# A change to a kernel

A Trainium2 kernel in raw Bass. Each change is traced through the code before it is run; then its result is given, and at the end why.

## The inputs

The reference program's inputs, by name, type and shape:

~~~text
x: float32 [128, 64, 256]
adj: int32 [128, 64, 64]
L0_gnn_W_proj: float32 [256, 256]
L0_gnn_W_att: float32 [8, 64]
L0_gnn_b_att: float32 [8]
L1_gnn_attn_w: float32 [3, 512]
L1_gnn_attn_b: float32 [3]
L1_gnn_W1: float32 [3, 256, 1024]
L1_gnn_b1: float32 [3, 1024]
L1_gnn_W2: float32 [3, 1024, 256]
L1_gnn_b2: float32 [3, 256]
L1_gnn_g1: float32 [3, 256]
L1_gnn_beta1: float32 [3, 256]
L1_gnn_g2: float32 [3, 256]
L1_gnn_beta2: float32 [3, 256]
~~~

## The kernel

This version passes the check below. Parts that the changes do not touch are left out, as marked.

~~~python
from contextlib import ExitStack
import concourse.bass as bass
from concourse import mybir
F32 = mybir.dt.float32
F32R = mybir.dt.float32r
I32 = mybir.dt.int32
ALU = mybir.AluOpType
ACT = mybir.ActivationFunctionType
AX = mybir.AxisListType.X
P = 128
NEG = -1e30
SLOPE = 0.2
# ... lines 13 to 20 left out
class Steps:
    def __init__(self, eng, sem, per):
        self.eng, self.sem, self.per, self.base, self.k = eng, sem, per, 0, 0
# ... lines 24 to 29 left out
    def done(self, instruction):
# ... lines 31 to 34 left out
def graph_net(nc, x, adj, w_proj, w_att, b_att, attn_w, attn_b, w1, b1, w2, b2, g1, beta1, g2, beta2, out):
    B, N, D = x.shape
    H, K2 = w_att.shape
    HK = K2 // 2
    L, _, F = w1.shape
    NT = B * N // P
    GPT = P // N
    KD = D // P
    CF = F // P
    TG = 4
    NG = NT // TG
# ... lines 46 to 48 left out
    SLOTS = L * QG
    WC = D + 2 * H
    HC = HK + 1
    HP = H // 2
# ... lines 53 to 56 left out
    res_d = nc.dram_tensor("first_block_out", (P, NT, D), F32, kind="Internal").ap()
    act_d = nc.dram_tensor("second_block_in", (P, NT, D), F32, kind="Internal").ap()
# ... lines 59 to 61 left out
    with ctx:
        def sb(name, shape, dt=F32, where=None):
            return (where or ctx).enter_context(nc.sbuf_tensor(name, shape, dt))
        def sem(name):
            return ctx.enter_context(nc.semaphore(name))
        bank = [ctx.enter_context(nc.psum_tensor(f"bank{i}", [P, 512], F32)) for i in range(6)]
        heads2 = ctx.enter_context(nc.psum_tensor("bank6_7", [P, 2, 512], F32))
        bank += [heads2[:, 0, :], heads2[:, 1, :]]
        ident = sb("ident", [P, P])
        node_of = sb("node_of", [P, N])
        same_graph = sb("same_graph", [P, P])
        minus_half = sb("minus_half", [P, TG])
# ... lines 74 to 79 stand in the diff
        XR = QG * TG
        xin = sb("xin", [P, XR, D])
        adjin = sb("adjin", [P, XR, N], I32)
        x_cur = xin[:].rearrange("p (g t) d -> p g t d", g=QG)
        adj_raw = adjin[:].rearrange("p (g t) j -> p g t j", g=QG)
# ... lines 85 to 88 left out
        raw = sb("raw_weights", [P, L, KD * F])
        raw_end = raw[:].rearrange("p l f -> p (l f)")
        TP = TG // 2
        def in_raw(at, *shape):
# ... lines 93 to 96 left out
            return raw_end[:, at:at + size].rearrange(f"p ({' '.join(names)}) -> p {' '.join(names)}",
# ... lines 98 to 102 left out
        scored2, leaky2, shifted2 = (in_raw(at, TG, N) for at in (2560, 2816, 3072))
# ... lines 104 to 108 left out
        ve_a, ve_f, ng_a, ng_f = (sb(n, [P, TG]) for n in ("ve_a", "ve_f", "ng_a", "ng_f"))
        rs_a, rs_f, nm_a, nm_f = (sb(n, [P, TG]) for n in ("rs_a", "rs_f", "nm_a", "nm_f"))
        first = ExitStack()
        second = ExitStack()
        with first:
# ... lines 114 to 126 stand in the diff
            hT = sb("hT", [P, 2, D], where=first)
            xh = sb("xh", [P, 4, H, HC], where=first)
            xh_other = sb("xh_other", [P, 4, HP, HC], where=first)
            src_hi, src_lo = (sb(n, [P, 4, H], F32R, where=first) for n in ("src_hi", "src_lo"))
            a_dst = sb("a_dst", [P, 4, H], where=first)
            dst_diag = sb("dst_diag", [P, 2, H, N], where=first)
            no_edge = sb("no_edge", [P, 2, N], F32R, where=first)
            ident_r = sb("ident_r", [P, P], F32R, where=first)
            scored, leaky, shifted = (sb(n, [P, H, N], where=first) for n in ("scored", "leaky", "shifted"))
            top = sb("top", [P, H], where=first)
            weights = sb("weights", [P, HP, 2, N], where=first)
            weights_T = sb("weights_T", [P, 2, HP, P], where=first)
            inv = sb("inv", [P, H], where=first)
            headout = sb("headout", [P, D], where=first)
            x_res = sb("x_res", [P, 8, D], where=first)
            x_act = sb("x_act", [P, 8, D], where=first)
            scratch = x_act[:].rearrange("p a d -> p (a d)")
            watt_row = scratch[:, 0:2 * D].rearrange("p (i h k) -> p i h k", i=2, h=H)
            prod = scratch[:, 2 * D:3 * D].rearrange("p (h k) -> p h k", h=H)
            stats = sb("stats", [P, 2, 6], where=first)
            mv = sb("mv", [P, 4, 2, 2], where=first)
            vare, neg, rstd, nmr = (sb(n, [P, 4, 2], where=first) for n in ("vare", "neg", "rstd", "nmr"))
            q_own, q_own_sp, q_ld, q_ne = sem("q_paused"), sem("q_sync_paused"), sem("tiles_loaded"), sem("q_no_edge")
            q_s0, q_s1, q_vs, q_vh = sem("q_stats_in"), sem("q_stats_result"), sem("q_score_steps"), sem("q_heads_steps")
            q_st = sem("first_stored")
            q_zero = sem("first_filled")
            q_mv, q_rs, q_nmr, q_h = sem("q_mean_var"), sem("q_rstd"), sem("q_shift"), sem("q_h")
            q_tr, q_hT = sem("q_h_turned"), sem("q_hT_kept")
            q_xp, q_xh, q_asd, q_diag = sem("q_proj"), sem("q_xh"), sem("q_src_dst"), sem("q_diag")
            q_bc, q_d, q_e = sem("q_masked_spread"), sem("q_shifted"), sem("q_weights")
            q_cp, q_identr, q_xs, q_own_pe = sem("q_scores_kept"), sem("q_ident_r"), sem("q_xh_other"), sem("q_tensor_paused")
# ... lines 158 to 164 stand in the diff
                    step(tau, tau)
                with eng.Fori(HEAD // 4, NT // 4) as i:
                    for t in range(4):
                        step(i * 4 + t, t)
                for tau in range(NT, NT + LAG):
                    step(tau, tau)
# ... lines 171 to 178 stand in the diff
                return raw[:].rearrange("p l f -> p (l f)").rearrange("p (n d) -> p n d", d=W2P)[:, tau - HEAD, :]
            def w2_part(w, tau):
                return w.rearrange("p l c d -> p (l c d)").rearrange("p (n d) -> p n d", d=W2P)[:, tau - HEAD, :]
            def counted(S):
                return not isinstance(S, int) or 0 <= S < NT + 9
            def first_sync(sp, tail):
                def load_group(g, part):
                    pause(sp, q_ld, 32 * g, q_own_sp)
                    sp.dma_start(xin[:, part * 4:part * 4 + 4, :], x_v[:, bass.ts(g, 4), :]).then_inc(q_ld, 16)
                    sp.dma_start(adjin[:, part * 4:part * 4 + 4, :], adj_v[:, bass.ts(g, 4), :]).then_inc(q_ld, 16)
                def store_group(g, half):
                    pause(sp, q_res, 4 * g + 4, q_own_sp)
                    pause(sp, q_act, 4 * g + 4, q_own_sp)
                    pause(sp, q_st, 32 * g, q_own_sp)
# ... lines 193 to 210 stand in the diff
                                 row(attn_w.rearrange("l d -> (l d)"), L * 2 * D)).then_inc(s_rows, 16)
                    sp.dma_start(attb_row[:], row(attn_b, L)).then_inc(s_rows, 16)
                def exchange(T, r):
                    pause(sp, q_xh, T + 1, q_own_sp)
# ... lines 215 to 217 left out
                    sp.dma_start(xh_other[N:P, r % 4], xh[0:N, r % 4, HP:H]).then_inc(q_xs, 16)
                def step(tau, t, m):
                    if has(tau - 4):
                        exchange(tau - 4, t - 4)
                    if t % 4 == 3 and (not isinstance(tau, int) or 4 <= m + 2 < NG):
                        pause(sp, q_res, (m - 1) * 4, q_own_sp)
                        load_group(m + 2, (t // 4 + 2) % 4)
                    if t % 4 == 1 and (not isinstance(tau, int) or 0 <= m - 3 < NG):
# ... lines 226 to 228 left out
                with sp.Fori(1, NT // 16 - 1) as i:
                    for t in range(16):
                        step(i * 16 + t, t, i * 4 + t // 4)
                for tau in range(NT - 16, NT + LAG):
                    step(tau, tau, tau // 4)
                    tail(tau)
                for g in range((NT + LAG - 2) // 4 - 2, NG):
# ... lines 236 to 259 stand in the diff
                                    rows = slice(e * N, (e + 1) * N)
                                    value = xh[rows, r % 4, e * HP + p, :] if e == g else xh_other[rows, r % 4, p, :]
                                    mm = pe.matmul(heads2[g * N:(g + 1) * N, e, p * P:p * P + HC],
                                                   weights_T[rows, r % 2, p, g * N:(g + 1) * N], value, start=True, stop=True)
                        mm.then_inc(q_ag, 1)
                    T, r = tau - 2, (t - 2)
                    if has(T):
                        if isinstance(T, int) and T == 0:
                            pe.wait_ge(s_const, 2)
                        pe.wait_ge(q_h, T + 1)
                        at_least(pe, q_hT, T - 1)
                        for k in range(KD):
                            mm = pe.transpose(bank[r % 2][:, k * P:(k + 1) * P], hrelu[:, r % 2, k * P:(k + 1) * P], ident[:])
                        mm.then_inc(q_tr, 1)
                    T, r = tau - 7, (t - 7)
                    if has(T):
                        pe.wait_ge(q_e, T + 1)
                        at_least(pe, q_ev, T)
                        for p in range(HP):
                            mm = pe.transpose(bank[5][:, p * P:(p + 1) * P], weights[:, p].rearrange("p e j -> p (e j)"), ident[:])
                        mm.then_inc(q_wt, 1)
                    T, r = tau - 5, (t - 5)
                    if has(T):
                        if isinstance(T, int) and T == 0:
# ... lines 284 to 286 left out
                        at_least(pe, q_vs, 2 * T - 1)
                        S = bank[4][:].rearrange("p (h j) -> p h j", h=H)
                        pe.matmul(S, ident_r[:], no_edge[:, r % 2].unsqueeze(1).broadcast_to([P, H, N]), start=True, stop=False)
                        pe.wait_ge(q_asd, 3 * T + 3)
                        for a in (src_hi, src_lo):
                            pe.matmul(S, ident_r[:], a[:, r % 4, :].unsqueeze(2).broadcast_to([P, H, N]), start=False, stop=False)
                        pe.wait_ge(q_diag, 2 * T + 2)
                        pe.matmul(bank[4][:], same_graph[:], dst_diag[:, r % 2].rearrange("p h j -> p (h j)"),
                                  start=False, stop=True).then_inc(q_bc, 1)
                    T, r = tau - 3, (t - 3)
                    if has(T):
                        if isinstance(T, int) and T == 0:
                            pe.wait_ge(s_su, 2 * KD * 2)
                        pe.wait_ge(q_hT, T + 1)
                        at_least(pe, q_xh, T - 1)
                        at_least(pe, q_asd, 3 * (T - 1))
                        for k in range(KD):
                            mm = pe.matmul(bank[2 + r % 2][:, 0:WC], hT[:, r % 2, k * P:(k + 1) * P], wcat[:, k, :],
                                           start=(k == 0), stop=(k == KD - 1))
# ... lines 306 to 325 stand in the diff
                        at_least(act, q_ag, T - 3)
                        at_least(act, q_xs, 32 * (T - 3))
                        if isinstance(T, int) and T == 0:
                            act.wait_ge(q_zero, 1)
                        act.copy(xh[:, r % 4, :, 0:HK], bank[2 + r % 2][:, 0:D].rearrange("p (h k) -> p h k", h=H)).then_inc(q_xh, 1)
                    if splits_w2(tau):
                        act.copy(w2_part(w2_hi, tau), raw_part(tau)).then_inc(s_whi, 1)
                    T, r = tau - 2, (t - 2)
                    if has(T):
                        act.wait_ge(q_tr, T + 1)
                        at_least(act, q_xp, T - 1)
                        act.copy(hT[:, r % 2, :], bank[r % 2][:, 0:D]).then_inc(q_hT, 1)
                    T, r = tau - 7, (t - 7)
                    if has(T):
                        act.wait_ge(q_wt, T + 1)
                        at_least(act, q_ag, T - 1)
                        act.copy(weights_T[:, r % 2].rearrange("p h i -> p (h i)"), bank[5][:]).then_inc(q_ev, 1)
                    T, r = tau - 1, (t - 1)
                    if has(T):
                        act.wait_ge(q_nmr, T + 1)
                        at_least(act, q_tr, T - 1)
                        act.activation(hrelu[:, r % 2, :], xin[:, T % XR, :], ACT.Relu,
                                       bias=nmr[:, r % 4, 0:1], scale=rstd[:, r % 4, 0:1]).then_inc(q_h, 1)
                    T = tau - 5
                    if has(T):
                        act.wait_ge(q_bc, T + 1)
                        at_least(act, q_vs, 2 * T - 1)
                        act.copy(scored[:].rearrange("p h j -> p (h j)"), bank[4][:]).then_inc(q_cp, 1)
# ... lines 354 to 360 left out
                    if has(T):
# ... lines 362 to 364 left out
                        act.activation(x_act[:, T % 8, :],
                                       x_res[:, T % 8, :], ACT.Relu,
                                       bias=nmr[:, (r + 1) % 4, 1:2], scale=rstd[:, (r + 1) % 4, 1:2]).then_inc(q_act, 1)
                    if isinstance(tau, int) and tau == HEAD - 1:
                        act.wait_ge(s_w2, 16 * L)
                        act.sem_inc(s_ready, 1)
                steps(act, step, tail)
            def first_gpsimd(pool, tail):
# ... lines 373 to 384 left out
                def step(tau, t):
                    if splits_w2(tau):
                        pool.wait_ge(s_whi, 4 * L + 1 + (tau - HEAD))
                        pool.tensor_tensor(w2_part(w2_lo, tau), raw_part(tau),
                                           w2_part(w2_hi, tau).bitcast(F32), ALU.subtract).then_inc(s_w2lo, 1)
                    S, r = tau, t
                    if counted(S):
# ... lines 392 to 399 stand in the diff
                    T, r = tau - 8, (t - 8)
                    if has(T):
                        pool.wait_ge(q_vh, 2 * T + 2)
                        if r % 4 == 0:
                            at_least(pool, q_st, 8 * (T - 4))
                        pool.tensor_tensor(x_res[:, T % 8, :], headout[:], xin[:, T % XR, :], ALU.add).then_inc(q_res, 1)
                    T, r = tau - 4, (t - 4)
                    if has(T):
                        pool.wait_ge(q_asd, 3 * T + 2)
                        at_least(pool, q_bc, T - 1)
                        for hs in (slice(0, H // 2), slice(H // 2, H)):
                            pool.tensor_tensor(dst_diag[:, r % 2, hs], node_of[:].unsqueeze(1).broadcast_to([P, H // 2, N]),
                                               a_dst[:, r % 4, hs].unsqueeze(2).broadcast_to([P, H // 2, N]),
                                               ALU.mult).then_inc(q_diag, 1)
                    if counted(tau):
                        pool.wait_ge(q_rs, tau + 1)
                        pool.tensor_tensor(nmr[:, t % 4, :], neg[:, t % 4, :], rstd[:, t % 4, :], ALU.mult).then_inc(q_nmr, 1)
                steps(pool, step, tail)
            def first_vector(dve, tail):
# ... lines 419 to 422 left out
                dve.wait_ge(s_cat, 16 * (KD + 2))
                done = 0
                for k in range(KD):
                    for i in range(2):
                        if done:
                            dve.wait_ge(s_su, done)
                        dve.tensor_tensor(prod[:], wcat[:, k, 0:D].rearrange("p (h k) -> p h k", h=H), watt_row[:, i],
                                          ALU.mult).then_inc(s_su, 1)
                        dve.wait_ge(s_su, done + 1)
                        dve.tensor_reduce(wcat[:, k, D + i * H:D + (i + 1) * H], prod[:], AX, ALU.add).then_inc(s_su, 1)
                        done += 2
                dve.memset(xh[:, :, :, HK:HC], 1.0).then_inc(q_zero, 1)
# ... lines 435 to 438 left out
                score = Steps(dve, q_vs, 2)
                heads = Steps(dve, q_vh, 2)
                def step(tau, t):
                    T, r = tau - 4, (t - 4)
                    if has(T):
                        at_least(dve, q_bc, T - 1)
                        dve.tensor_scalar(no_edge[:, r % 2], adjin[:, T % XR, :], 0.0, NEG, ALU.is_le, ALU.mult).then_inc(q_ne, 1)
                    if has(tau):
# ... lines 447 to 456 stand in the diff
                        dve.wait_ge(q_cp, scores + 1)
                        at_least(dve, q_d, scores)
                        score.done(dve.scalar_tensor_tensor(leaky[:], bank[4][:].rearrange("p (h j) -> p h j", h=H), SLOPE,
                                                            scored[:], ALU.mult, ALU.max))
# ... lines 461 to 463 left out
                    if has(scores):
                        score.wait()
                        score.done(dve.tensor_reduce(top[:], leaky[:], AX, ALU.max))
# ... lines 467 to 475 left out
                    if has(T):
                        dve.wait_ge(q_xh, T + 1)
                        at_least(dve, q_bc, T - 3)
                        dve.tensor_copy(src_hi[:, r % 4, :], bank[2 + r % 2][:, D:D + H]).then_inc(q_asd, 1)
                    T = tau - 8
                    if has(T):
# ... lines 482 to 484 left out
                        heads.done(dve.reciprocal(inv[:].unsqueeze(2), G[:, :, HK:HC]))
                    if counted(tau):
                        dve.wait_ge(q_mean, tau + 1)
                        dve.tensor_scalar(neg[:, t % 4].unsqueeze(2), mv[:, t % 4, :, 0:1], -1.0, None, ALU.mult)
                        dve.tensor_scalar(vare[:, t % 4].unsqueeze(2), mv[:, t % 4, :, 1:2], EPS, None, ALU.add).then_inc(q_mv, 1)
                    if has(scores):
                        score.wait()
                        at_least(dve, q_e, scores)
                        dve.tensor_tensor(shifted[:], leaky[:], top[:].unsqueeze(2).broadcast_to([P, H, N]),
                                          ALU.subtract).then_inc(q_d, 1)
                    T = tau - 8
                    if has(T):
                        heads.wait()
                        at_least(dve, q_res, T)
                        heads.done(dve.scalar_tensor_tensor(headout[:].rearrange("p (h k) -> p h k", h=H), G[:, :, 0:HK],
                                                            0.0, inv[:].unsqueeze(2).broadcast_to([P, H, HK]),
                                                            ALU.max, ALU.mult))
                    T, r = tau - 4, (t - 4)
                    if has(T):
                        at_least(dve, q_diag, 2 * (T - 3))
                        if isinstance(T, int) and T == 0:
                            dve.wait_ge(s_batt, 16)
                        X = bank[2 + r % 2]
                        dve.tensor_tensor(a_dst[:, r % 4, :], X[:, D + H:D + 2 * H], batt_row[:], ALU.add).then_inc(q_asd, 1)
# ... lines 509 to 521 stand in the diff
            c1_row, g2_row, beta2_row = (sb(n, [P, L, D], where=second) for n in ("c1_row", "g2_row", "beta2_row"))
            x_fin = sb("x_fin", [P, 2, TG, D], where=second)
            HRING = 3
            hid_hi, hid_lo = (sb(n, [P, HRING, TOK], F32R, where=second) for n in ("hid_hi", "hid_lo"))
            y_tok = sb("y_tok", [P, 2, TG, D], where=second)
            HID, FF = (bank[0], bank[1], bank[4]), (bank[2], bank[3])
            SPREAD = ATT_T = bank[5]
            AGG = NT_B = (bank[6], bank[7])
# ... lines 530 to 544 left out
            s_nT, s_nhi, s_nlo, s_base = sem("nT"), sem("nT_hi_ready"), sem("nT_lo_ready"), sem("base_ready")
            s_b, s_g2, s_c1 = sem("bias_rows_loaded"), sem("g2_rows_loaded"), sem("c1_row_made")
            b2_row = y_tok[:, 0, 0:L, :]
# ... lines 548 to 554 left out
            def first_part_over(eng):
                eng.wait_ge(q_act, NT)
                eng.wait_ge(q_nmr, NT + 9)
                eng.wait_ge(q_vh, 2 * NT)
                eng.wait_ge(q_ag, NT)
                eng.wait_ge(q_st, 32 * NG)
            def layer_group(s):
                return s % SLOTS // QG, s % QG
            def ahead(s, last):
                return [not last or s + n < SLOTS for n in (1, 2, 3)]
            def second_sync(sp):
# ... lines 566 to 572 left out
                def tail(tau):
                    g, at = divmod(tau - (NT - 3), 4)
                    if at == 0 and g >= 0:
                        sp.wait_ge(q_res, NT - XR + TG * (g + 1))
                        load(0, g)
                    if tau == NT + 4:
                        sp.wait_ge(s_w2lo, NT - HEAD)
                        exchange(0, 0)
                        exchange(0, 1)
                def before():
                    first_part_over(sp)
                    with nc.allow_non_contiguous_dma(reason="broadcast rows"):
                        for dst, src, done in ((c1_row[:], beta1, s_b), (b2_row, b2, s_b),
                                               (g2_row[:], g2, s_g2), (beta2_row[:], beta2, s_g2)):
                            sp.dma_start(dst.rearrange("p l d -> p (l d)"),
                                         row(src.rearrange("l d -> (l d)"), L * D)).then_inc(done, 16)
# ... lines 589 to 628 left out
            def second_tensor(pe):
# ... lines 630 to 636 left out
                def turn_attn(V, s):
                    pe.wait_ge(s_at, V + 1)
                    for t in range(TP):
                        mm = pe.transpose(ATT_T[:, t * P:(t + 1) * P], attn[:, t].rearrange("p e j -> p (e j)"), ident[:])
                    mm.then_inc(s_atT, 1)
                def aggregate(V, s):
                    l, q = layer_group(s)
                    pause(pe, s_atk, V + 1, s_own_pe)
                    pause(pe, s_xo, 32 * V + 32, s_own_pe)
                    for t in range(TP):
                        for e in range(2):
                            for g in range(GPT):
                                rows = slice(e * N, (e + 1) * N)
                                value = x_cur[rows, q, e * TP + t, :] if e == g else x_other[rows, s % 2, t, :]
                                mm = pe.matmul(AGG[e][g * N:(g + 1) * N, t * D:(t + 1) * D],
                                               attn_T[rows, t, g * N:(g + 1) * N], value, start=True, stop=True)
                    mm.then_inc(s_agg, 1)
                def turn_n(V, s):
                    for k in range(KD):
                        if k == 0:
                            pe.wait_ge(s_n, TG * (V + 1))
                        for t in range(TG):
                            mm = pe.transpose(NT_B[k][:, t * P:(t + 1) * P], n_tok[:, s % 2, t, k * P:(k + 1) * P], ident[:])
                        mm.then_inc(s_nT, 1)
                def hidden(U, s, c):
                    l, g = layer_group(s)
                    if c == 0:
                        pe.wait_ge(s_nlo, KD * (U + 1))
                    at_least(pe, s_split, CF * U + c - 2)
                    for k in range(KD):
                        for p, (w, a) in enumerate(((w1_hi, nT_hi), (w1_hi, nT_lo), (w1_lo, nT_hi))):
                            mm = pe.matmul(HID[(CF * s + c) % 3][:], w[:, l, k, c * P:(c + 1) * P], a[:, s % 2, k, :],
                                           start=(k == 0 and p == 0), stop=(k == KD - 1 and p == 2))
                    mm.then_inc(s_hid, 1)
                def output(U, s, c):
                    l, g = layer_group(s)
                    r = (CF * s + c) % HRING
                    pe.wait_ge(s_split, CF * U + c + 1)
                    if c == 0:
                        at_least(pe, s_y, TG * U)
                    for t in range(TG):
                        for p, (a, w) in enumerate(((hid_hi, w2_hi), (hid_hi, w2_lo), (hid_lo, w2_hi))):
                            mm = pe.matmul(FF[t // 2][:, (t % 2) * D:(t % 2 + 1) * D], a[:, r, t * P:(t + 1) * P],
# ... lines 680 to 686 stand in the diff
                        spread(0, 0)
                    if tau == NT + 8:
                        turn_attn(0, 0)
                    if tau == NT + 9:
                        pe.wait_ge(q_vh, 2 * NT)
                        aggregate(0, 0)
                def before():
                    spread(1, 1)
                    turn_n(0, 0)
# ... lines 696 to 702 stand in the diff
                        U = i * SLOTS + s
                        nxt, nxt2, nxt3 = ahead(s, last)
                        for c in range(CF):
                            hidden(U, s, c)
# ... lines 707 to 716 left out
                        for c in range(CF - BEHIND, CF):
# ... lines 718 to 720 left out
            def second_scalar(act):
                def gelu(U, s, c):
                    l, g = layer_group(s)
                    h = HID[(CF * s + c) % 3]
                    act.wait_ge(s_hid, CF * U + c + 1)
                    act.activation(h[:], h[:], ACT.Gelu, bias=b1_col[:, l, c:c + 1]).then_inc(s_gelu, 1)
                def high(U, s, c):
                    act.wait_ge(s_gelu, CF * U + c + 1)
                    at_least(act, s_ff, CF * U + c + 1 - HRING)
                    act.copy(hid_hi[:, (CF * s + c) % HRING, :], HID[(CF * s + c) % 3][:]).then_inc(s_hi, 1)
                def norm_y(U, par, ts):
                    for t in ts:
                        act.wait_ge(s_nmf, U + 1)
                        act.activation(y_tok[:, par, t, :], y_tok[:, par, t, :], ACT.Identity, bias=nm_f[:, t:t + 1],
                                       scale=rs_f[:, t:t + 1]).then_inc(s_yn, 1)
# ... lines 736 to 740 left out
                def keep_attn(V, s):
                    act.wait_ge(s_atT, V + 1)
                    at_least(act, s_agg, V)
                    act.copy(attn_T.rearrange("p t i -> p (t i)"), ATT_T[:, 0:TP * P]).then_inc(s_atk, 1)
                def norm_n(V, s):
                    act.wait_ge(s_nma, V + 1)
                    for t in range(TG):
# ... lines 748 to 756 stand in the diff
                    if tau == NT + 8:
# ... lines 758 to 767 stand in the diff
                        nxt, nxt2, nxt3 = ahead(s, last)
                        for c in range(CF):
                            gelu(U, s, c)
                            if nxt and c == 0:
                                keep_attn(U + 1, s + 1)
                            high(U, s, c)
# ... lines 774 to 785 left out
            def second_gpsimd(pool):
# ... lines 787 to 789 left out
                def post(i, s):
                    l, g = layer_group(s)
# ... lines 792 to 794 left out
                    xg = x_cur[:, g] if l < L - 1 else y
                    for h in HALF:
                        pool.tensor_tensor(xg[:, h], y[:, h], g2_row[:, l].unsqueeze(1).broadcast_to([P, TG // 2, D]),
                                           ALU.mult).then_inc(s_x, 1)
                    for n, h in enumerate(HALF):
                        pool.wait_ge(s_x, 4 * U + 9 + n)
                        pool.tensor_tensor(xg[:, h], xg[:, h], beta2_row[:, l].unsqueeze(1).broadcast_to([P, TG // 2, D]),
                                           ALU.add).then_inc(s_x, 1)
                def finish(i, s):
                    l, g = layer_group(s)
                    U = i * SLOTS + s
                    if s % SLOTS // QG == L - 1:
                        pool.wait_ge(s_res[g % 2], 16 * (i * (QG // 2) + g // 2 + 1))
                        for n, h in enumerate(HALF):
                            pool.wait_ge(s_x, 4 * U + 11 + n)
                            pool.tensor_tensor(x_fin[:, g % 2, h], x_fin[:, g % 2, h], y_tok[:, s % 2, h],
                                               ALU.add).then_inc(s_fin, 1)
                def make_base(V, s):
                    l, g = layer_group(s)
                    pool.wait_ge(s_n, TG * (V + 1))
                    pool.wait_ge(s_nT, KD * (V + 1))
                    base = n_tok[:, s % 2]
                    for h in HALF:
                        pool.tensor_tensor(base[:, h], base[:, h], g1_row[:, l].unsqueeze(1).broadcast_to([P, TG // 2, D]),
                                           ALU.mult).then_inc(s_base, 1)
                    for n, h in enumerate(HALF):
                        pool.wait_ge(s_base, 4 * V + 1 + n)
                        pool.tensor_tensor(base[:, h], base[:, h], c1_row[:, l].unsqueeze(1).broadcast_to([P, TG // 2, D]),
                                           ALU.add).then_inc(s_base, 1)
                def scale_n(V):
# ... lines 825 to 828 left out
                    pool.tensor_tensor(nm_a[:], ng_a[:], rs_a[:], ALU.mult).then_inc(s_nma, 1)
                def scale_y(U):
# ... lines 831 to 834 left out
                    pool.tensor_tensor(nm_f[:], ng_f[:], rs_f[:], ALU.mult).then_inc(s_nmf, 1)
                def before():
# ... lines 837 to 840 left out
                    pool.tensor_tensor(c1_row[:], c1_row[:], b2_row, ALU.add).then_inc(s_c1, 1)
# ... lines 842 to 863 left out
            def second_vector(dve):
                score = Steps(dve, s_sc, 9)
                def low(U, s, c):
                    r = (CF * s + c) % HRING
                    dve.wait_ge(s_hi, CF * U + c + 1)
                    dve.tensor_tensor(hid_lo[:, r, :], HID[(CF * s + c) % 3][:], hid_hi[:, r, :].bitcast(F32),
                                      ALU.subtract).then_inc(s_split, 1)
                def take_y(i, s):
                    U = i * SLOTS + s
                    dve.wait_ge(s_ff, CF * (U + 1))
                    dve.wait_ge(s_base, 4 * U + 4)
                    dve.wait_ge(s_x, 4 * U + 4)
                    if 0 <= s - 2 - (L - 1) * QG:
                        dve.wait_ge(s_fin, 2 * (i * QG + s + 1 - (L - 1) * QG))
                    elif s < 2:
                        dve.wait_ge(s_fin, 2 * (i * QG + s + 1))
                    for t in range(TG):
                        dve.tensor_tensor(y_tok[:, s % 2, t, :], FF[t // 2][:, (t % 2) * D:(t % 2 + 1) * D], n_tok[:, s % 2, t, :],
                                          ALU.add).then_inc(s_y, 1)
# ... lines 883 to 886 left out
                def spread_y(U):
# ... lines 888 to 893 left out
                    dve.tensor_scalar(ve_f[:].unsqueeze(2), mv_f[:, :, 1:2], EPS, None, ALU.add).then_inc(s_vef, 1)
                def dots_of(i, s, ts):
# ... lines 896 to 902 left out
                    for t in ts:
                        for j, dst in enumerate((s_src, s_dst)):
                            n = 2 * t + j
                            at_least(dve, s_dots, 8 * V + n)
                            dve.tensor_tensor_reduce(dots, x_cur[:, g, t, :], att_row[:, l, j, :], 1.0, 0.0,
                                                     ALU.mult, ALU.add, dst[:, t:t + 1]).then_inc(s_dots, 1)
                def diagonal(i, s):
# ... lines 910 to 917 left out
                    dve.tensor_tensor(dst_lo[:], s_dst[:], dst_hi[:].bitcast(F32), ALU.subtract).then_inc(s_dhi, 1)
                    dve.tensor_tensor(diag_hi[:], node_of[:].unsqueeze(1).broadcast_to([P, TG, N]),
                                      dst_hi[:].bitcast(F32).unsqueeze(2).broadcast_to([P, TG, N]), ALU.mult).then_inc(s_dg, 1)
                    dve.wait_ge(s_dhi, 2 * V + 2)
                    dve.tensor_tensor(diag_lo[:], node_of[:].unsqueeze(1).broadcast_to([P, TG, N]),
                                      dst_lo[:].unsqueeze(2).broadcast_to([P, TG, N]), ALU.mult).then_inc(s_dg, 1)
                    if l == 0:
# ... lines 925 to 927 left out
                        score.done(dve.tensor_scalar(mask[:, g], mask_sum, 0.0, NEG, ALU.is_le, ALU.mult))
# ... lines 929 to 932 left out
                def scores(i, s):
                    l, g = layer_group(s)
# ... lines 935 to 938 left out
                    for t in range(TG):
                        score.done(dve.scalar_tensor_tensor(scored2[:, t, :], SPREAD[:, t * N:(t + 1) * N], src_b[:, t:t + 1],
                                                            mask[:, g, t, :], ALU.add, ALU.add))
                    score.wait()
                    score.done(dve.scalar_tensor_tensor(leaky2, scored2, SLOPE, scored2, ALU.mult, ALU.max))
                    score.wait()
                    score.done(dve.tensor_reduce(top2[:], leaky2, AX, ALU.max))
                    score.wait()
                    at_least(dve, s_at, V)
                    dve.tensor_tensor(shifted2, leaky2, top2[:].unsqueeze(2).broadcast_to([P, TG, N]),
                                      ALU.subtract).then_inc(s_sh, 1)
                def row_sums(V):
                    dve.wait_ge(s_at, V + 1)
                    dve.tensor_reduce(row_sum[:].rearrange("p (e t) -> p e t", e=2), attn.rearrange("p t e j -> p e t j"),
                                      AX, ALU.add).then_inc(s_inv, 1)
# ... lines 954 to 956 left out
                def residual(i, s):
                    l, g = layer_group(s)
# ... lines 959 to 961 left out
                    for t in range(TG):
                        dve.scalar_tensor_tensor(n_tok[:, s % 2, t, :], AGG[t // 2][:, (t % 2) * D:(t % 2 + 1) * D],
                                                 row_inv[:, t:t + 1], x_cur[:, g, t, :], ALU.mult, ALU.add).then_inc(s_u, 1)
# ... lines 965 to 968 left out
                def spread_n(V):
                    at_least(dve, s_nma, V)
                    pause(dve, s_sta, TG * V + TG, s_own)
                    for t in range(TG):
                        dve.bn_aggr(mv_a[:, t, :], st_a[:, t, :]).then_inc(s_mva, 1)
                    dve.wait_ge(s_mva, TG * V + TG)
# ... lines 975 to 984 stand in the diff
                    if tau == NT + 4:
                        dve.wait_ge(s_w2lo, NT - HEAD)
                        dve.wait_ge(s_rows, 16 * 3)
                        dots_of(0, 0, range(0, 2))
                    if tau == NT + 5:
                        dots_of(0, 0, range(2, 4))
                        diagonal(0, 0)
                    if tau == NT + 6:
                        scores(0, 0)
                    if tau == NT + 7:
                        dots_of(0, 1, range(0, 2))
                    if tau == NT + 8:
                        row_sums(0)
                        row_invs(0)
                        residual(0, 0)
                        stats_n(0, 0)
                        spread_n(0)
                    if tau == NT + 9:
# ... lines 1003 to 1008 stand in the diff
                    dots_of(0, 2, range(TG))
                    diagonal(0, 2)
                def some(i, which, last):
                    for s in which:
# ... lines 1013 to 1024 left out
                        low(U, s, 0)
                        low(U, s, 1)
# ... lines 1027 to 1029 left out
                        low(U, s, 2)
                        if nxt:
                            spread_n(U + 1)
                        low(U, s, 3)
                        if nxt2:
                            scores(i, s + 2)
                        low(U, s, 4)
                        low(U, s, 5)
                        if nxt:
                            split_n(U + 1, s + 1)
                        low(U, s, 6)
                        if nxt3:
                            dots_of(i, s + 3, range(0, 2))
                        low(U, s, 7)
# ... lines 1044 to 1089 left out
~~~

## The check

Each version is built for the chip and then run in the instruction-level simulator with its race detector on. The run must end, and the outputs must be finite and agree with the reference within bounds. A version can fail by a data race, a semaphore race, a deadlock, NaN or inf, wrong values, a read of memory that it has not written, or a refusal by the build. The simulator fills memory that was never written with NaN and refuses most reads of bytes that still belong to an earlier tile.

## Change 1, to the kernel above

~~~diff
--- before.py
+++ after.py
@@ -74,6 +74,7 @@
         w1_hi, w1_lo = (sb(n, [P, L, KD, F], F32R) for n in ("w1_hi", "w1_lo"))
         w2_hi, w2_lo = (sb(n, [P, L, CF, D], F32R) for n in ("w2_hi", "w2_lo"))
         b1_col = sb("b1_col", [P, L, CF])
+        g1_col = sb("g1_col", [P, L, KD])
         g1_row = sb("g1_row", [P, L, D])
         att_row = sb("att_row", [P, L, 2, D])
         attb_row = sb("attb_row", [P, L])
@@ -114,13 +115,14 @@
             wcat = sb("wcat", [P, KD, WC], where=first)
             batt_row = sb("batt_row", [P, H], where=first)
             b1_raw = sb("b1_raw", [P, L, CF], where=first)
-            g1_col, beta1_col = (sb(n, [P, L, KD], where=first) for n in ("g1_col", "beta1_col"))
+            beta1_col = sb("beta1_col", [P, L, KD], where=first)
+            beta1_parts = sb("beta1_parts", [P, L, KD, 2], F32R, where=first)
             s_w1 = [sem(f"w1_loaded{l}") for l in range(L)]
             s_w2, s_ready = sem("w2_loaded"), sem("w2_seen")
             s_col, s_rows, s_cat, s_batt = sem("columns_loaded"), sem("rows_loaded"), sem("wcat_loaded"), sem("batt_loaded")
             s_fill, s_const, s_same = sem("consts_filled"), sem("consts_made"), sem("same_graph_made")
             s_su = sem("wcat_steps")
-            s_bias, s_b1 = sem("bias_products"), sem("bias_kept")
+            s_bias, s_b1, s_beta = sem("bias_products"), sem("bias_kept"), sem("beta_parts_made")
             s_whi, s_wlo, s_w2lo = sem("weight_hi"), sem("w1_lo_made"), sem("w2_lo_made")
             W1P, W2P = KD * F // 4, L * CF * D // (NT - 16)
             hrelu = sb("hrelu", [P, 2, D], where=first)
@@ -158,7 +160,7 @@
             q_wt, q_ev, q_ag = sem("q_weights_T"), sem("q_weights_T_kept"), sem("q_heads")
             q_res, q_mean, q_act = sem("q_res"), sem("q_mean"), sem("q_act")
             HEAD, LAG = 16, 10
-            FIRST_PART = 2
+            W1_PARTS = {5: (0, 1), 6: (2, 3), 7: (4, 5), 8: (6, 7), 9: (8,), 10: (9,), 11: (10,), 12: (11,)}
             assert W2P * (NT - HEAD) == L * CF * D
             def steps(eng, step, tail):
                 for tau in range(HEAD):
@@ -171,8 +173,10 @@
                     tail(tau)
             def has(T):
                 return not isinstance(T, int) or 0 <= T < NT
-            def splits_w1(tau):
-                return isinstance(tau, int) and FIRST_PART <= tau < FIRST_PART + 4 * L
+            def w1_parts(tau):
+                return W1_PARTS.get(tau, ()) if isinstance(tau, int) else ()
+            def w1_part(w, part):
+                return w[:, part // 4].rearrange("p c f -> p (c f)")[:, part % 4 * W1P:(part % 4 + 1) * W1P]
             def splits_w2(tau):
                 return not isinstance(tau, int)
             def raw_part(tau):
@@ -193,18 +197,17 @@
                     sp.dma_start(res_d[:, bass.ts(g, 4), :], x_res[:, half * 4:half * 4 + 4, :]).then_inc(q_st, 16)
                     sp.dma_start(act_d[:, bass.ts(g, 4), :], x_act[:, half * 4:half * 4 + 4, :]).then_inc(q_st, 16)
                 with nc.allow_non_contiguous_dma(reason="small columns, broadcast rows"):
+                    load_group(0, 0)
                     for k in range(KD):
                         sp.dma_start(wcat[:, k, 0:D], w_proj[k * P:(k + 1) * P, :]).then_inc(s_cat, 16)
                     for i in range(2):
                         sp.dma_start(watt_row[:, i], w_att[:, i * HK:(i + 1) * HK].rearrange("(a h) k -> a h k", a=1)
                                      .broadcast_to([P, H, HK])).then_inc(s_cat, 16)
-                    sp.dma_start(beta1_col[:], beta1.rearrange("l (c p) -> p l c", p=P)).then_inc(s_col, 16)
-                    sp.dma_start(b1_raw[:], b1.rearrange("l (c p) -> p l c", p=P)).then_inc(s_col, 16)
-                    sp.dma_start(g1_col[:], g1.rearrange("l (c p) -> p l c", p=P)).then_inc(s_col, 16)
-                    load_group(0, 0)
                     sp.dma_start(batt_row[:], row(b_att, H)).then_inc(s_batt, 16)
                     for g in range(1, 4):
                         load_group(g, g)
+                    for col, src, n in ((beta1_col, beta1, KD), (g1_col, g1, KD), (b1_raw, b1, CF)):
+                        sp.dma_start(col[:], src.rearrange("l (c p) -> p l c", p=P)).then_inc(s_col, 16)
                     sp.dma_start(g1_row[:].rearrange("p l d -> p (l d)"),
                                  row(g1.rearrange("l d -> (l d)"), L * D)).then_inc(s_rows, 16)
                     sp.dma_start(att_row[:].rearrange("p l a d -> p (l a d)"),
@@ -236,24 +239,11 @@
                     store_group(g, g % 2)
             def first_tensor(pe, tail):
                 def step(tau, t):
-                    if isinstance(tau, int) and tau < 2 * L:
-                        l, half = tau // 2, tau % 2
-                        if tau == 0:
-                            pe.wait_ge(s_col, 48)
-                        pe.wait_ge(s_w1[l], 16)
-                        for c in range(half * CF // 2, (half + 1) * CF // 2):
-                            for k in range(KD):
-                                mm = pe.matmul(bank[7][:, H * HC + l * CF + c:H * HC + l * CF + c + 1],
-                                               raw[:, l, k * F + c * P:k * F + (c + 1) * P], beta1_col[:, l, k:k + 1],
-                                               start=(k == 0), stop=(k == KD - 1))
-                        mm.then_inc(s_bias, 1)
                     T, r = tau - 8, (t - 8)
                     if has(T):
                         pause(pe, q_ev, T + 1, q_own_pe)
                         pause(pe, q_xs, 32 * T + 32, q_own_pe)
                         pause(pe, q_vh, 2 * T, q_own_pe)
-                        if isinstance(T, int) and T == 0:
-                            pe.wait_ge(s_b1, 1)
                         for p in range(HP):
                             for e in range(2):
                                 for g in range(GPT):
@@ -306,20 +296,16 @@
                         mm.then_inc(q_xp, 1)
                 steps(pe, step, tail)
             def first_scalar(act, tail):
-                act.wait_ge(s_cat, 16 * (KD + 2))
-                for l in range(L):
-                    act.dma_start(raw[:, l].rearrange("p (c f) -> p c f", c=KD),
-                                  w1[l].rearrange("(c p) f -> p c f", p=P)).then_inc(s_w1[l], 16)
                 def step(tau, t):
-                    w1_part = tau - FIRST_PART
-                    if splits_w1(tau):
-                        l, q = w1_part // 4, w1_part % 4
-                        if w1_part == 0:
-                            act.wait_ge(s_col, 48)
-                        act.wait_ge(s_bias, 2 * (l + 1))
-                        act.activation(w1_hi[:, l].rearrange("p c f -> p (c f)")[:, q * W1P:(q + 1) * W1P],
-                                       raw[:, l, q * W1P:(q + 1) * W1P], ACT.Copy,
-                                       scale=g1_col[:, l, q // 2:q // 2 + 1]).then_inc(s_whi, 1)
+                    if isinstance(tau, int) and tau == 2:
+                        act.wait_ge(q_ld, 64)
+                        for l in range(L):
+                            act.dma_start(raw[:, l].rearrange("p (c f) -> p c f", c=KD),
+                                          w1[l].rearrange("(c p) f -> p c f", p=P)).then_inc(s_w1[l], 16)
+                    for part in w1_parts(tau):
+                        l, q = part // 4, part % 4
+                        act.wait_ge(s_w1[l], 16)
+                        act.copy(w1_part(w1_hi, part), raw[:, l, q * W1P:(q + 1) * W1P]).then_inc(s_whi, 1)
                     T, r = tau - 4, (t - 4)
                     if has(T):
                         act.wait_ge(q_xp, T + 1)
@@ -392,8 +378,8 @@
                         pool.wait_ge(q_mv, S + 1)
                         at_least(pool, q_act, S - 12)
                         pool.tensor_tensor(rstd[:, r % 4, :], vare[:, r % 4, :], minus_half[:, 0:2], ALU.pow).then_inc(q_rs, 1)
-                    if splits_w1(tau) and (tau - FIRST_PART) % 4 == 3:
-                        l = (tau - FIRST_PART) // 4
+                    if w1_parts(tau) and w1_parts(tau)[-1] % 4 == 3:
+                        l = w1_parts(tau)[-1] // 4
                         pool.wait_ge(s_wlo, 4 * (l + 1))
                         pool.dma_start(raw[:, l].rearrange("p (c d) -> p c d", c=CF),
                                        w2[l].rearrange("(c p) d -> p c d", p=P)).then_inc(s_w2, 16)
@@ -447,10 +433,12 @@
                         if t % 4 == 0:
                             pause(dve, q_ld, 32 * (tau // 4 + 1), q_own)
                         dve.bn_stats(stats[:, 0, :], xin[:, tau % XR, :]).then_inc(q_s0, 1)
-                    if isinstance(tau, int) and tau == 2 * L:
-                        dve.wait_ge(s_bias, 2 * L)
-                        dve.tensor_tensor(b1_col[:].rearrange("p l c -> p (l c)"), bank[7][:, H * HC:H * HC + L * CF],
-                                          b1_raw[:].rearrange("p l c -> p (l c)"), ALU.add).then_inc(s_b1, 1)
+                    if isinstance(tau, int) and tau == HEAD - 1:
+                        dve.wait_ge(s_col, 48)
+                        dve.tensor_copy(beta1_parts[:, :, :, 0], beta1_col[:]).then_inc(s_beta, 1)
+                        dve.wait_ge(s_beta, 1)
+                        dve.tensor_tensor(beta1_parts[:, :, :, 1], beta1_col[:], beta1_parts[:, :, :, 0].bitcast(F32),
+                                          ALU.subtract).then_inc(s_beta, 1)
                     scores = tau - 6
                     if has(scores):
                         score.unit(scores)
@@ -509,13 +497,11 @@
                         dve.wait_ge(q_asd, 3 * T + 1)
                         dve.tensor_tensor(src_lo[:, r % 4, :], X[:, D:D + H], src_hi[:, r % 4, :].bitcast(F32),
                                           ALU.subtract).then_inc(q_asd, 1)
-                    if splits_w1(tau):
-                        part = tau - FIRST_PART
+                    for part in w1_parts(tau):
                         l, q = part // 4, part % 4
-                        high, low = (w[:, l].rearrange("p c f -> p (c f)")[:, q * W1P:(q + 1) * W1P] for w in (w1_hi, w1_lo))
                         dve.wait_ge(s_whi, part + 1)
-                        dve.scalar_tensor_tensor(low, raw[:, l, q * W1P:(q + 1) * W1P], g1_col[:, l, q // 2:q // 2 + 1],
-                                                 high.bitcast(F32), ALU.mult, ALU.subtract).then_inc(s_wlo, 1)
+                        dve.tensor_tensor(w1_part(w1_lo, part), raw[:, l, q * W1P:(q + 1) * W1P],
+                                          w1_part(w1_hi, part).bitcast(F32), ALU.subtract).then_inc(s_wlo, 1)
                 steps(dve, step, tail)
         with second:
             nT_hi, nT_lo = (sb(n, [P, 2, KD, TOK], F32R, where=second) for n in ("nT_hi", "nT_lo"))
@@ -680,7 +666,26 @@
                                            w[:, l, c, :], start=(c == 0 and t % 2 == 0 and p == 0),
                                            stop=(c == CF - 1 and p == 2), skip_group_check=True)
                     mm.then_inc(s_ff, 1)
+                def bias(l):
+                    if l == 0:
+                        pe.wait_ge(q_hT, NT)
+                        pe.wait_ge(s_beta, 2)
+                        pe.wait_ge(s_whi, 4 * L)
+                        pe.wait_ge(s_wlo, 4 * L)
+                    for c in range(CF):
+                        at = 2 * (l * CF + c)
+                        for k in range(KD):
+                            for w in (w1_hi, w1_lo):
+                                mm = pe.matmul(bank[0][:, at:at + 2], w[:, l, k, c * P:(c + 1) * P], beta1_parts[:, l, k, :],
+                                               start=(c == 0 and k == 0 and w is w1_hi and l == 0),
+                                               stop=(k == KD - 1 and w is w1_lo), skip_group_check=True)
+                    mm.then_inc(s_bias, 1)
                 def tail(tau):
+                    if tau == NT + 5:
+                        bias(0)
+                    if tau == NT + 7:
+                        bias(1)
+                        bias(2)
                     if tau == NT + 6:
                         pe.wait_ge(s_samer, 1)
                         pe.wait_ge(q_ev, NT)
@@ -696,7 +701,7 @@
                     pe.wait_ge(s_whi, 4 * L + NT - HEAD)
                     pe.wait_ge(s_wlo, 4 * L)
                     pe.wait_ge(s_w2lo, NT - HEAD)
-                    for done, count in ((q_hT, NT), (q_xh, NT), (q_asd, 3 * NT), (q_vs, 2 * NT), (q_cp, NT)):
+                    for done, count in ((q_hT, NT), (q_xh, NT), (q_asd, 3 * NT), (q_vs, 2 * NT), (q_cp, NT), (s_b1, 2)):
                         pe.wait_ge(done, count)
                 def some(i, which, last):
                     for s in which:
@@ -748,9 +753,10 @@
                         act.activation(n_tok[:, s % 2, t, :], n_tok[:, s % 2, t, :], ACT.Identity, bias=nm_a[:, t:t + 1],
                                        scale=rs_a[:, t:t + 1]).then_inc(s_n, 1)
                 def split_n(V, s):
+                    l, g = layer_group(s)
                     for k in range(KD):
                         act.wait_ge(s_nT, KD * V + k + 1)
-                        act.copy(nT_hi[:, s % 2, k, :], NT_B[k][:]).then_inc(s_nhi, 1)
+                        act.activation(nT_hi[:, s % 2, k, :], NT_B[k][:], ACT.Copy, scale=g1_col[:, l, k:k + 1]).then_inc(s_nhi, 1)
                 def tail(tau):
                     if tau == NT + 7:
                         exp(0, 0)
@@ -758,10 +764,11 @@
                         keep_attn(0, 0)
                 def before():
                     norm_n(0, 0)
+                    act.wait_ge(s_col, 48)
                     first_part_over(act)
                     split_n(0, 0)
                     exp(1, 1)
-                    act.wait_ge(s_b1, 1)
+                    act.wait_ge(s_b1, 2)
                 def some(i, which, last):
                     for s in which:
                         U = i * SLOTS + s
@@ -975,10 +982,11 @@
                     dve.tensor_scalar(ng_a[:].unsqueeze(2), mv_a[:, :, 0:1], -1.0, None, ALU.mult)
                     dve.tensor_scalar(ve_a[:].unsqueeze(2), mv_a[:, :, 1:2], EPS, None, ALU.add).then_inc(s_vea, 1)
                 def split_n(V, s):
+                    l, g = layer_group(s)
                     for k in range(KD):
                         dve.wait_ge(s_nhi, KD * V + k + 1)
-                        dve.tensor_tensor(nT_lo[:, s % 2, k, :], NT_B[k][:], nT_hi[:, s % 2, k, :].bitcast(F32),
-                                          ALU.subtract).then_inc(s_nlo, 1)
+                        dve.scalar_tensor_tensor(nT_lo[:, s % 2, k, :], NT_B[k][:], g1_col[:, l, k:k + 1],
+                                                 nT_hi[:, s % 2, k, :].bitcast(F32), ALU.mult, ALU.subtract).then_inc(s_nlo, 1)
                 def tail(tau):
                     if tau == NT:
                         dve.tensor_copy(same_graph_r[:], same_graph[:]).then_inc(s_samer, 1)
@@ -1003,6 +1011,11 @@
                         dots_of(0, 1, range(2, 4))
                         diagonal(0, 1)
                 def before():
+                    dve.wait_ge(s_bias, L)
+                    products = bank[0][:, 0:2 * L * CF].rearrange("p (l c e) -> p l c e", l=L, e=2)
+                    dve.tensor_tensor(b1_col[:], products[:, :, :, 0], b1_raw[:], ALU.add).then_inc(s_b1, 1)
+                    dve.wait_ge(s_b1, 1)
+                    dve.tensor_tensor(b1_col[:], products[:, :, :, 1], b1_col[:], ALU.add).then_inc(s_b1, 1)
                     first_part_over(dve)
                     split_n(0, 0)
                     scores(0, 1)
~~~

### Trace

1. Hunks in order.
- `g1_col` moves out of `first` and becomes permanent.
- `beta1_col` stays in `first`; `beta1_parts` [P,L,KD,2] F32R and semaphore `s_beta` are new.
- `FIRST_PART` gives way to `W1_PARTS`; new helpers `w1_parts` and `w1_part`.
- Sync: `load_group(0, 0)` goes first, the three column loads go after group 3.
- Tensor: the early bias matmuls into bank 7 and two waits (`s_col` 48, `s_b1` 1) go.
- Scalar: w1 loads move to tau 2 behind `q_ld` 64; the split no longer scales by g1.
- GpSimd: the w2 load condition changes.
- Vector: the `b1_col` sum leaves tau 6; `beta1_parts` is made at tau 15; the w1 low part becomes a plain subtract.
- Tensor tail: `bias(0)` at NT+5, `bias(1)` and `bias(2)` at NT+7, into bank 0; `before` waits `s_b1` 2.
- Scalar and Vector `split_n` scale by `g1_col`; Scalar waits `s_col` 48 and `s_b1` 2.
- Vector `before` builds `b1_col` in two adds.

2. Sizes. FF packs two D blocks in a 512-column bank and NT_B has one bank per k, so D=256 and KD=2. `HP * P` fills bank 5 (512), so HP=4, H=8, N=64, HC=33. `low(U, s, 7)` gives CF=8; twelve parts give L=3. WC=272, TOK=512.

3. Loads. `q_ld` 64 on Scalar at tau 2: group g is issued only after `pause(sp, q_ld, 32 * g, ...)`, so 64 means groups 0 and 1 complete. No other DMA can fill the count early. `s_w1[l]` has one DMA each and is awaited at 16 before `raw` is read. The removed `s_cat` wait on Scalar protected only the launch time of w1; Vector keeps its own `dve.wait_ge(s_cat, 16 * (KD + 2))`.

4. Weight split. Parts run at tau 5: 0,1; 6: 2,3; 7: 4,5; 8: 6,7; 9..12: 8,9,10,11. Vector waits `s_whi` part+1, one increment per part in order. The w2 loads fire where the last part is 3 mod 4: tau 6 (l=0), 8 (l=1), 12 (l=2), each behind `s_wlo` 4, 8, 12. The bias matmuls no longer read `raw`, so overwriting it needs no wait on them. Scalar at tau 15 waits for `16 * L` on `s_w2`. Counts agree with the later `4 * L + 1 + (tau - HEAD)`.

5. Is `beta1_parts` right? Vector waits `s_col` 48, the full total of the three loads, copies, waits `s_beta` 1, then subtracts. Tensor waits `s_beta` 2, `s_whi` 12 and `s_wlo` 12. Both matmul operands are F32R. Column 0 of each pair sums (w_hi+w_lo) by beta high, column 1 by beta low; the two Vector adds join them. Arithmetic: n·g1·w1 replaces n·(g1·w1), and beta·w1 is unscaled, as before. Values are sound.

6. Does bank 0 accumulate properly? The last transposes into bank 0 or 1 are at tau NT+1 and `pe.wait_ge(q_hT, NT)` covers the evacuation. Only the first matmul has `start`; the Trainium skill's PSUM page says this clears the bits of the bank in the quadrants written. M is 128, so all four are cleared. Each later column pair finds clear bits, overwrites once, then adds. 48 columns fit. The next user, `hidden`, stands behind `(s_b1, 2)`. Closed there.

7. Lifetimes. `b1_raw` and `beta1_parts` live in `first`. The second stack reuses those bytes: that is what `first_part_over` exists for. Its waits are `q_act`, `q_nmr`, `q_vh`, `q_ag`, `q_st`; neither `s_bias` nor `s_b1` is among them. Formerly the `b1_raw` read was at tau 6, with Tensor waiting `s_b1` 1 before its first head, so `q_ag` carried the order. Both the early read and that wait are gone.

8. Addresses from the common base: `wcat` 2·272·4 = 2176 bytes, `batt_row` 32 to 2208, `b1_raw` 3·8·4 = 96, so 2208 to 2304. Small padding changes little. The first tensor of `second` is `nT_hi`, 2·2·512·4 = 8192 bytes; `nT_hi[:, 0, 1, :]` is 2048 to 4096. It covers `b1_raw` and the beta tensors.

9. Who writes it first? Scalar's `split_n(0, 0)` after `first_part_over(act)`, at k=1 behind `s_nT` 2. Is `beta1_parts` safe? `s_nT` comes from `turn_n(0, 0)`, issued on Tensor after `bias(2)`; matmuls complete in program order by the Trainium skill's TensorE page. That one is closed.

10. Is `b1_raw` safe? Its reader is `dve.tensor_tensor(b1_col[:], products[:, :, :, 0], b1_raw[:], ALU.add)` in Vector's `before`, after `diagonal(0, 1)` of tau NT+9. Scalar's write is behind `s_nma`, `s_col`, the first-part counts and `s_nT` 2. `s_nT` needs `s_n` 4 (Scalar's own norm) and Tensor's earlier `spread(1, 1)`, whose body is left out; it likely depends at most on Vector's tail work such as `diagonal(0, 1)`. Scalar's `act.wait_ge(s_b1, 2)` stands after `split_n(0, 0)` and `exp(1, 1)`. Tensor's `s_b1` wait also stands after `turn_n(0, 0)`. So Vector's read and Scalar's write have no edge between them.

11. Could the Vector reads form a cycle or stall? `s_bias` 3 comes from Tensor's tail, before `before`; Vector's tail signals do not need `s_b1`. No deadlock appears. Vector's own `nT_lo` write starts after the 8192 bytes of `nT_hi`, clear of `b1_raw`. Sync's `c1_row` starts after 16384 bytes of nT tensors, clear of `b1_raw`.

12. New `split_n` operands: per-partition fp32 `g1_col` in SBUF, one PSUM tensor input on Vector, legal. `g1_col` is permanent and both readers have awaited `s_col` 48.

13. Weighing: arithmetic, bank use and counts hold. The one fault is the late `b1_raw` read against Scalar's `nT_hi[:, 0, 1]` write over the same bytes. A race detector that follows semaphore order should report it, even if Vector usually reads in time. The forecast is a data race; the remaining doubt is the exact placement and the omitted lines.

Verdict before the run: it fails with a data race (chance of passing: 14 in 100).

### Result

The version failed with a data race.

~~~text
RaceCondition: Single-core race (core 0)
WRITE(nT_hi) without proper synchronization with prior op READ(b1_raw) which is DVE instruction #1077, but this WRITE is only synchronized with DVE instructions through #1074.
Prior Instruction I-12262 : DVE TensorTensor wait:S[bias_products]>=3 out=[dt.float32@b1_col_set:[[24, 128], [1, 24]]] in=[dt.float32@bank0_set:[[512, 128], [2, 24]], dt.float32@b1_raw_set:[[24, 128], [1, 24]]] op=AluOpType.add  update:S[bias_kept]++1
Current Instruction I-7995 : ACT Activation wait:S[nT]>=2 out=[dt.float32r@nT_hi_set+512:[[2048, 128], [1, 512]]] in=[dt.float32@bank6_7_set+512:[[1024, 128], [1, 512]], 0, dt.float32@g1_col_set+1:[[6, 128], [1, 1]], 0] func=ActivationFunctionType.Copy  update:S[nT_hi_ready]++1
~~~

## Trying a fix

Steps 8 to 10 found it. Scalar's `nT_hi` write at offset 512, waiting `s_nT` 2, is ordered only through DVE #1074; the `b1_raw` read is #1077. The existing `s_b1` wait must precede Scalar's `split_n(0, 0)`, the only printed foreign writer over those bytes.

~~~diff
--- before.py
+++ after.py
@@ -767,7 +767,7 @@
                     act.wait_ge(s_col, 48)
                     first_part_over(act)
+                    act.wait_ge(s_b1, 2)
                     split_n(0, 0)
                     exp(1, 1)
-                    act.wait_ge(s_b1, 2)
                 def some(i, which, last):
                     for s in which:
~~~

Scalar now writes `nT_hi` after both Vector adds, so the `b1_raw` read is ordered. Those adds need `s_bias` 3 from Tensor's tail and Vector's own tail; neither printed path needs Scalar's `split_n` or `exp(1, 1)`, and `norm_n(0, 0)` still precedes the wait, so a cycle is unlikely. No count or allocation changes. What remains is a second race or wrong value that this first report hid, or a dependence in a left-out line. Chance of passing: 87 in 100.

The patched version passed the check.

The run confirms that the moved wait closes the race and that the bias values and remaining waits hold in the simulator; the patched version was not run on a chip. The patch cures the fault. It gives up the overlap of Scalar's `split_n(0, 0)` with Vector's two adds, though count 1 would already cover the read. A wait for `s_b1` in `first_part_over` could be another place; no run tested it.

## Why change 1 failed

The deciding rule is that a write into reused bytes needs a semaphore path from the last read on another engine; it comes from the run's report, and the overlap from the code. Before the change, Tensor waited for the early sum before its first heads, so the `q_ag` wait in `first_part_over` carried the order. The Trainium skill's architecture page calls unsynced concurrent access a real hazard.

On a chip. It could add activation values in place of `b1` whenever Scalar gets there first; not run.

The trace in hindsight. The forecast was right, by the real cause. Steps 7, 8 and 10 decided it. Step 1 is false in "two waits (`s_col` 48, `s_b1` 1) go": three go on Tensor, `pe.wait_ge(s_w1[l], 16)` being the third. This did not affect the finding.

Step 10 rested on the omitted body of `spread(1, 1)`; the report of the failing run settles that doubt, since the order it found stops short of the read. Step 8 allowed for padding; the reported offset confirms the start of the written block, and the report itself confirms the overlap. The trace named no second fault, and the patched version showed none.

To carry over. When a read of a buffer from a closed allocation scope moves later, or a wait that carried its completion is removed, check that every other engine's first write to the reused bytes is ordered after that read, by a wait of its own or by a chain of waits through other engines; a wait placed after the write does not order that write.
